# A change to a kernel

A Trainium2 kernel in raw Bass. Each change is traced through the code before it is run; then its result is given, and at the end why.

## The inputs

The reference program's inputs, by name, type and shape:

~~~text
x: float32 [2, 256, 128]
ctx_1024: float32 [2, 512, 128]
g_xattn: float32 [1]
g_ffn: float32 [1]
L0_xattn_Wq1: float32 [128, 512]
L0_xattn_Wk1: float32 [128, 512]
L0_xattn_Wv1: float32 [128, 512]
L0_xattn_Wk2: float32 [128, 512]
L0_xattn_Wv2: float32 [128, 512]
L0_xattn_Wo: float32 [512, 128]
L0_xattn_bo: float32 [128]
L0_ffn_gate_w: float32 [128, 8]
L0_ffn_gate_b: float32 [8]
L0_ffn_w1: float32 [8, 128, 512]
L0_ffn_b1: float32 [8, 512]
L0_ffn_w2: float32 [8, 512, 128]
L0_ffn_b2: float32 [8, 128]
L0_ffn_ws1: float32 [128, 512]
L0_ffn_bs1: float32 [512]
L0_ffn_ws2: float32 [512, 128]
L0_ffn_bs2: float32 [128]
~~~

## The kernel

This version passes the check below. Parts that the changes do not touch are left out, as marked.

~~~python
from contextlib import ExitStack
from math import log
import concourse.bass as bass
from concourse import mybir
F32 = mybir.dt.float32
F16 = mybir.dt.float16
ALU = mybir.AluOpType
ACT = mybir.ActivationFunctionType
AX_X = mybir.AxisListType.X
P = 128
B = 2
T1 = 256
T2 = 512
D = 128
HEADS = 8
DH = 64
INNER = HEADS * DH
PAIRS = HEADS // 2
KEYS = T1 + T2
KT = KEYS // P
QT = T1 // P
NT = B * QT
NH = B * HEADS
E = 8
NE = E + 1
HID = 512
HC = HID // P
NW = 6
WK2, WK1, WQ, WV2, WV1, WO = range(NW)
# ... lines 30 to 32 left out
S_ACTV = 64.0
# ... lines 34 to 39 left out
PICKED = 3.0e38
KT2 = 2
UPP = KT // KT2
NPAIR = B * PAIRS
NU = NPAIR * UPP
RINGP = 7
# ... lines 46 to 49 left out
NF = B * NE
STEPS = FFN0 + NF + 4
BIAS_STEP = 13
EARLY = 5
EARLY_HI_STEP = (4, 6, 8, 10)
EARLY_LO_STEP = (6, 8, 10, 12)
# ... lines 56 to 66 stand in the diff
    p, c = divmod(s - CHUNK0, UPP)
    return (p, c) if 0 <= p < NPAIR else None
def shift_of(s):
    p, r = divmod(s + 1, UPP)
# ... lines 71 to 96 stand in the diff
ITEMS = [it for it, _ in PLACED]
# ... lines 98 to 108 stand in the diff
def items_at(s):
    if s >= 0:
        return late_items(s - 1)
    return [n for r in range(CHUNK0, 0) for n in late_items(r)] if s == -1 else []
def banks_of(n):
    return {BANK[n], BANK[n] + 1} if ITEMS[n][0] == "k" else {BANK[n]}
# ... lines 115 to 120 left out
LO_LAST = NU - 1
# ... lines 122 to 126 left out
    return sum(1 for m in SPLIT_HID if m <= k)
def plan_misc():
    uses = []
    for s in range(STEPS):
        if s == BIAS_STEP:
            uses.append(("b1", 0))
        for b, t in tail_of(s):
            uses.append((t, b))
    return {u: n for n, u in enumerate(uses)}
MISC = plan_misc()
def same_bank_before(use):
    return max([n + 1 for u, n in MISC.items() if n < MISC[use] and (u in IN_BANK6) == (use in IN_BANK6)], default=0)
def block_kernel(nc, x, ctx_in, g_xattn, g_ffn, Wq1, Wk1, Wv1, Wk2, Wv2, Wo, bo,
                 gate_w, gate_b, w1, b1, w2, b2, ws1, bs1, ws2, bs2, out):
    stack = ExitStack()
    with stack:
        def sb(name, shape, dt):
            return stack.enter_context(nc.sbuf_tensor(name, shape, dt))
        def sem(name):
            return stack.enter_context(nc.semaphore(name))
        x_sb = sb("x_sb", [P, NT, D], F32)
# ... lines 148 to 151 left out
        wa = sb("wa", [P, NW, 512], F32)
# ... lines 153 to 155 left out
        kflat = k_both[:, 0, :, :, :].rearrange("p a h n -> p (a h n)")
        hid = prob
        hid_hi = kflat[:, 0:HB * HC * T1].rearrange("p (u n) -> p u n", u=HB)
        hid_lo = kflat[:, HB * HC * T1:2 * HB * HC * T1].rearrange("p (u n) -> p u n", u=HB)
        ctx_sb = [wf[:, b, E - 1, :, :].rearrange("p a n -> p (a n)").bitcast(F32).rearrange("p (t d) -> p t d", d=D)
                  for b in range(B)]
# ... lines 162 to 178 stand in the diff
        x2h = sb("x2h", [P, 2, NT * P], F16)
        zeros = sb("zeros", [P, 256], F16)
        ident = sb("ident", [P, P], F32)
        b1_rows = sb("b1_rows", [NE * HC, P], F32)
        b1T = sb("b1T", [P, NE * HC], F32)
        b2_rows = sb("b2_rows", [NE, D], F32)
        gw = sb("gw", [P, E], F32)
        gb = sb("gb", [P, E], F32)
# ... lines 187 to 193 stand in the diff
        rstd = sb("rstd", [P, 2 * NT], F32)
        c_mhalf = sb("c_mhalf", [P, 2 * NT], F32)
        c_sw = sb("c_sw", [P, 1], F32)
        c_e = sb("c_e", [P, QT], F32)
        logit = sb("logit", [P, NT, 2 * E], F32)
        top8 = sb("top8", [P, NT, 8], F32)
# ... lines 200 to 202 left out
        first = sb("first", [P, NT, E], F32)
# ... lines 204 to 212 left out
        banks = stack.enter_context(nc.psum_tensor("banks", [P, 8, 512], F32))
        def span(first, n):
            return banks[:, first:first + 2, :].rearrange("p a n -> p (a n)")[:, 0:n]
        def max_bank(p, c):
            return 2 if (p, c) == (0, 1) else 0
# ... lines 218 to 225 stand in the diff
        ld_x = [sem(f"ld_x{b}") for b in range(B)]
        ld_small, ld_bo, ld_rows = sem("ld_small"), sem("ld_bo"), sem("ld_rows")
        ld_ctx = [sem(f"ld_ctx{b}") for b in range(B)]
        ld_w = [sem(f"ld_w{w}") for w in range(NW)]
        ld_f = [sem(f"ld_f{j}") for j in range(NE)]
        zeros_ready = sem("zeros_ready")
        consts = sem("consts")
# ... lines 233 to 239 left out
        item_ps = sem("item_ps")
        item_hi, item_lo = sem("item_hi"), sem("item_lo")
# ... lines 242 to 245 left out
        nmax_done = sem("nmax_done")
        shift_ps = sem("shift_ps")
        shift_done = sem("shift_done")
# ... lines 249 to 251 left out
        pl_done = sem("pl_done")
        pd_done = sem("pd_done")
        pv_ps = sem("pv_ps")
        o_done = sem("o_done")
        misc_ps = sem("misc_ps")
        misc_hi = sem("misc_hi")
        misc_done = sem("misc_done")
# ... lines 259 to 272 left out
        x_d = x.rearrange("b (t p) d -> b p t d", p=P)
        ctx_d = ctx_in.rearrange("b (t p) d -> b p t d", p=P)
# ... lines 275 to 282 left out
        def wait_hi(engine, item):
            if item in HI_BY_DVE:
                engine.wait_ge(q0_hi, HI_BY_DVE.index(item) + 1)
            else:
                engine.wait_ge(item_hi, EVICTED.index(item) + 1)
        def wait_lo(engine, item):
            if item in LO_BY_POOL:
                engine.wait_ge(item_pl, LO_BY_POOL.index(item) + 1)
            else:
                engine.wait_ge(item_lo, LO_BY_DVE.index(item) + 1)
        def wait_read(engine, item):
            if item in LO_BY_POOL:
                engine.wait_ge(item_raw, LO_BY_POOL.index(item) + 1)
            elif item in LO_BY_DVE:
                engine.wait_ge(item_lo, LO_BY_DVE.index(item) + 1)
# ... lines 298 to 309 stand in the diff
            kind = item[0]
            if kind == "k":
# ... lines 312 to 321 stand in the diff
            if item[0] == "v":
                return ap.rearrange("p (h d) -> p h d", d=DH)
            return ap
        def raw_of(item):
            return prob[:, RAW_SLOT[item], 0:KEYS if item[0] == "k" else INNER]
        block = stack.enter_context(nc.Block())
        @block.sync
        def _(sp):
            def load_a(w):
                if w == WO:
                    sp.dma_start(wa[:, w, :].rearrange("p (c n) -> p c n", n=D),
                                 Wo.rearrange("(c p) n -> p c n", p=P)).then_inc(ld_w[w], 16)
                else:
                    sp.dma_start(wa[:, w, :], w_d[w]).then_inc(ld_w[w], 16)
            def load_f(j):
                e = EORDER[j]
                slot = ring_f(j)
                src1, src2 = (ws1, ws2) if e == E else (w1[e], w2[e])
                if j >= RING:
                    sp.wait_ge(y_ps, j - RING + 1)
# ... lines 342 to 352 stand in the diff
            sp.dma_start(gb[:, :], gate_b.partition_broadcast(P)).then_inc(ld_rows, 16)
            sp.dma_start(gw[:, :], gate_w).then_inc(ld_rows, 16)
            sp.dma_start(b1_rows[0:E * HC, :], b1.rearrange("e (c p) -> (e c) p", p=P)).then_inc(ld_rows, 16)
            sp.dma_start(b1_rows[E * HC:, :], bs1.rearrange("(c p) -> c p", p=P)).then_inc(ld_rows, 16)
            sp.dma_start(b2_rows[0:E, :], b2).then_inc(ld_rows, 16)
            sp.dma_start(b2_rows[E:, :], bs2.rearrange("(a n) -> a n", a=1)).then_inc(ld_rows, 16)
            for j in range(1, NE):
                load_f(j)
            sp.wait_ge(y_done, QT * NE)
            sp.dma_start(out_d[0], acc[:, 0:QT, :]).then_inc(stored, 16)
            for t in range(QT):
                sp.wait_ge(y_done, QT * (NF - 1) + t + 1)
                sp.dma_start(out_d[1][:, t, :], acc[:, QT + t, :]).then_inc(stored, 16)
            sp.wait_ge(stored, 16 * (1 + QT))
        @block.gpsimd
        def _(pool):
            n = 0
            def link(ins):
                nonlocal n
                n += 1
                ins.then_inc(pool_chain, 1)
                pool.wait_ge(pool_chain, n)
            nc.gpsimd.memset(c_mhalf[:, :], -0.5).then_inc(consts, 1)
            link(nc.gpsimd.memset(ident[:, :], 0.0))
            nc.gpsimd.affine_select(out=ident[:, :], in_=ident[:, :], compare_op=ALU.not_equal, fill=1.0,
                                    base=0, pattern=[[-1, P]], channel_multiplier=1).then_inc(consts, 1)
            pool.wait_ge(consts, 2)
            link(nc.gpsimd.memset(pick_q[:, :, :], 0.0))
            for half in range(2):
                link(nc.gpsimd.affine_select(out=pick_q[:, :, :], in_=pick_q[:, :, :], compare_op=ALU.not_equal,
                                             fill=1.0 / SHIFT_ROW, base=-DH * half, pattern=[[-1, QT], [0, P]],
                                             channel_multiplier=1))
            nc.gpsimd.memset(nmax[:, :, :], 0.0).then_inc(consts, 1)
            nc.gpsimd.memset(ones_row[:, :], SHIFT_ROW).then_inc(consts, 1)
            for b in range(B):
# ... lines 388 to 394 stand in the diff
            nc.gpsimd.memset(pick8[:, :, :], NONE).then_inc(consts, 1)
            nc.gpsimd.memset(comb[:, :, :], 1.0).then_inc(consts, 1)
            def early_hi(j):
                pool.wait_ge(ld_f[j], 32)
                n = early_part(j)
                nc.gpsimd.tensor_tensor(flat(wf[:, 0, EORDER[j], 0:n, :]), flat(ring_f(j)[:, 0:n, :]),
                                        c_sw[:, :].broadcast_to([P, n * 512]), ALU.mult).then_inc(e_hi, 1)
            def early_scaled(j):
                src = ring_f(j).rearrange("p a n -> p (a n)")
                pool.wait_ge(e_hi, j + 1)
                nc.gpsimd.tensor_tensor(src, src, c_sw[:, :].broadcast_to([P, 2 * 512]), ALU.mult).then_inc(e_scaled, 1)
# ... lines 406 to 411 left out
            def item_lo_of(item):
                hi, lo = item_halves(item)
                pool.wait_ge(item_raw, LO_BY_POOL.index(item) + 1)
                nc.gpsimd.tensor_tensor(lo, item_like(item, raw_of(item)), hi, ALU.subtract).then_inc(item_pl, 1)
            def add_bias():
                pool.wait_ge(tanh_done, 1)
                pool.wait_ge(ld_bo, 16)
                link(nc.gpsimd.tensor_scalar(bo_sb[:, :], bo_sb[:, :], gates[:, 2:3], None, ALU.mult))
# ... lines 420 to 431 stand in the diff
                                        p_hi[:, u % RINGP, :, :].rearrange("p a n -> p (a n)"),
                                        ALU.subtract).then_inc(pl_done, 1)
            for i in range(STEPS):
# ... lines 435 to 440 stand in the diff
                k = i - FFN0 - 1
                if k in SPLIT_HID:
                    pool.wait_ge(hh_done, hid_splits(k))
                    pool.wait_ge(hh_act, hid_splits(k))
                    nc.gpsimd.tensor_tensor(hid_lo[:, k % HB, :], hid[:, k % NHID, :], hid_hi[:, k % HB, :],
                                            ALU.subtract).then_inc(hl_done, 1)
                for b, s in tail_of(i - 1):
                    if s == TAIL_WO:
                        t = NT + QT * b
                        at = slice(QT * b, QT * b + QT)
                        pool.wait_ge(var_ready, B + b + 1)
# ... lines 452 to 455 left out
                        nc.gpsimd.tensor_tensor(away[:, 1, at], away[:, 0, at], rstd[:, t:t + QT],
                                                ALU.mult).then_inc(rstd_ready, 1)
                    if s == TAIL_GATE:
# ... lines 459 to 462 left out
                        for t in range(QT * b, QT * b + QT):
                            link(nc.gpsimd.tensor_scalar(first[:, t, :], logit[:, t, 0:E], top8[:, t, 0:1],
                                                         gexp[:, t:t + 1], ALU.is_equal, ALU.max))
                        link(nc.gpsimd.tensor_scalar(mask[:, at, :], marked[:, at, 0:E], PICKED, None, ALU.is_equal))
                        nc.gpsimd.tensor_tensor(first[:, at, :], first[:, at, :], mask[:, at, :],
# ... lines 468 to 477 stand in the diff
                act.wait_ge(tanh_done, 1)
                nc.scalar.activation(scales[:, 1:2], gates[:, 3:4], ACT.Copy, scale=1.0 / S_W).then_inc(scales_done, 1)
            def item_of(n):
                item = ITEMS[n]
# ... lines 482 to 491 left out
            def raw_item(item):
                n = ITEMS.index(item)
                act.wait_ge(item_hi, EVICTED.index(item) + 1)
                for m, other in enumerate(LO_BY_POOL[:LO_BY_POOL.index(item)]):
# ... lines 496 to 502 stand in the diff
                if ITEMS[n] in LO_BY_POOL:
                    raw_item(ITEMS[n])
            def exp_unit(u):
                act.wait_ge(score_ps, u + 1)
                if u >= RINGE:
                    act.wait_ge(pl_done, u - RINGE + 1)
                elif u in RAW_SLOT.values():
                    act.wait_ge(item_pl, max(m + 1 for m, it in enumerate(LO_BY_POOL) if RAW_SLOT[it] == u))
                nc.scalar.activation(prob[:, u % RINGE, :], units(u).rearrange("p a n -> p (a n)"), ACT.Exp,
                                     scale=DH ** -0.5 / S_SCORE).then_inc(exp_done, 1)
# ... lines 513 to 519 stand in the diff
                act.wait_ge(rstd_ready, B + b + 1)
                for t in range(QT * b, QT * b + QT):
                    nc.scalar.activation(xn[:, t, :], acc[:, t, :], ACT.Identity, bias=away[:, 1, t:t + 1],
                                         scale=rstd[:, NT + t:NT + t + 1]).then_inc(xn_ready, 1)
            def combine(b):
# ... lines 525 to 530 left out
                nc.scalar.activation(comb_g[:, tiles, :], comb[:, tiles, :], ACT.Identity,
                                     scale=gates[:, 3:4]).then_inc(comb_ready, 1)
                nc.scalar.activation(comb_s[:, tiles, :], comb[:, tiles, :], ACT.Identity,
                                     scale=scales[:, 1:2]).then_inc(comb_ready, 1)
            for i in range(CHUNK0, STEPS):
# ... lines 536 to 540 left out
                for b, s in tail_of(i - 1):
                    if s == TAIL_X:
                        act.wait_ge(misc_ps, MISC[(s, b)] + 1)
                        nc.scalar.activation(x2h[:, 0, b * T1:(b + 1) * T1], misc[:, 0:T1], ACT.Copy,
                                             scale=S_ACTV).then_inc(misc_hi, 1)
                if 0 <= i < NU:
                    exp_unit(i)
                    make_hi(i)
                for n in late_items(i):
# ... lines 550 to 555 stand in the diff
                if 0 <= k < NF:
                    e = EORDER[k % NE]
                    if k < 2:
                        act.wait_ge(pl_done, NU - 2 + k)
                    elif k == 2:
                        act.wait_ge(pd_done, 1)
# ... lines 562 to 571 left out
                    if k in SPLIT_HID:
                        act.wait_ge(y_ps, k - HB + 1)
                        act.wait_ge(gelu_done, HC * (k + 1))
                        cols = slice(HC // 2 * T1, HC * T1)
# ... lines 576 to 587 left out
        def _(dve):
            n_chain = 0
            n_mhi = 0
            def mark(ins):
                nonlocal n_chain
                n_chain += 1
                ins.then_inc(dve_chain, 1)
            def settle():
                dve.wait_ge(dve_chain, n_chain)
            def link(ins):
                mark(ins)
                settle()
            def row_statistics(src, first, tiles):
# ... lines 601 to 603 left out
                for t in range(tiles):
                    last = nc.vector.bn_aggr(mv[:, first + t, :], stats[:, first + t, :])
# ... lines 606 to 614 left out
            def normalise_rows(src, first, tiles, phase):
                dve.wait_ge(rstd_ready, phase)
                for t in range(tiles):
                    nc.vector.tensor_scalar(xn[:, (first + t) % NT, :], src[:, t, :], mv[:, first + t, 0:1],
                                            rstd[:, first + t:first + t + 1], ALU.subtract,
                                            ALU.mult).then_inc(xn_ready, 1)
            def item_of(n):
# ... lines 622 to 625 left out
                hi, lo = item_halves(item)
                nc.vector.scalar_tensor_tensor(out=lo, in0=item_like(item, item_out(n)), scalar=S_ACTV, in1=hi,
                                               op0=ALU.mult, op1=ALU.subtract).then_inc(item_lo, 1)
            nc.vector.memset(zeros[:, :], 0.0).then_inc(zeros_ready, 1)
# ... lines 630 to 638 stand in the diff
            def part_max(p, c):
                dve.wait_ge(max_ps, UPP * p + c + 1)
                if c < QT:
                    first = max_bank(p, c)
                    src, dst = banks[:, first:first + 2, :], part[:, p % 2, 0, :, c]
# ... lines 644 to 646 left out
            def whole_max(p):
                if p == 0:
                    dve.wait_ge(consts, 4)
                dve.wait_ge(part_done, UPP * (p + 1))
# ... lines 651 to 653 left out
            def shift_out(p):
                dve.wait_ge(shift_ps, p + 1)
                if p >= 2:
                    dve.wait_ge(score_ps, UPP * (p - 1))
                nc.vector.scalar_tensor_tensor(
# ... lines 659 to 673 stand in the diff
            def gate_sums(b):
                tiles = slice(QT * b, QT * b + QT)
                dve.wait_ge(gate_done, b + 1)
                link(nc.vector.tensor_reduce(gsum[:, tiles], first[:, tiles, :], AX_X, ALU.add))
                nc.vector.reciprocal(gtop[:, tiles, 0], gsum[:, tiles]).then_inc(gate_sum, 1)
            def tail(b, s):
                nonlocal n_mhi
                tiles = slice(QT * b, QT * b + QT)
                cols = slice(b * T1, (b + 1) * T1)
                dve.wait_ge(misc_ps, MISC[(s, b)] + 1)
# ... lines 684 to 692 stand in the diff
                        out=acc[:, tiles, :].rearrange("p t d -> p (t d)"), in0=misc[:, 0:QT * D],
                        scalar=gates[:, 2:3], in1=x_sb[:, tiles, :].rearrange("p t d -> p (t d)"),
                        op0=ALU.mult, op1=ALU.add).then_inc(misc_done, 1)
                    dve.wait_ge(misc_done, MISC[(s, b)] + 1)
                    row_statistics(acc[:, tiles, :], NT + QT * b, QT)
# ... lines 698 to 700 left out
                elif s == TAIL_GATE:
                    nc.vector.tensor_tensor(logit[:, tiles, 0:E], misc[:, 0:QT * E].rearrange("p (t e) -> p t e", e=E),
                                            gb[:, :].unsqueeze(1).broadcast_to([P, QT, E]),
                                            ALU.add).then_inc(misc_done, 1)
                    dve.wait_ge(misc_done, MISC[(s, b)] + 1)
# ... lines 706 to 709 left out
                    for t in range(QT * b, QT * b + QT):
                        last = nc.vector.match_replace(marked[:, t, :], pick8[:, t, :], logit[:, t, :], PICKED)
# ... lines 712 to 734 left out
            for i in range(CHUNK0, STEPS):
                k = i - FFN0 - 1
                if k in SPLIT_HID:
                    dve.wait_ge(y_ps, k - HB + 1)
                    dve.wait_ge(gelu_done, HC * k + HC // 2)
                    cols = slice(0, HC // 2 * T1)
                    nc.vector.tensor_copy(hid_hi[:, k % HB, cols], hid[:, k % NHID, cols]).then_inc(hh_done, 1)
# ... lines 742 to 746 left out
                for b in range(B):
                    if i == COMB_STEP[b]:
                        gate_sums(b)
                if i - 1 == LO_LAST:
                    last_lo(LO_LAST)
# ... lines 752 to 759 stand in the diff
                    if c == UPP - 1:
                        whole_max(p)
                if i < 0:
                    for n in items_at(i):
# ... lines 764 to 794 left out
        def _(pe):
# ... lines 796 to 805 left out
            pe.wait_ge(consts, 2)
            def read_out(n, banks):
                for m in sorted({last_in(n, bank) for bank in banks} - {None}):
                    wait_read(pe, ITEMS[m])
            def item_of(n):
                item = ITEMS[n]
                kind = item[0]
                dst = item_out(n)
                read_out(n, banks_of(n))
                if kind == "tx":
                    if item[1] == 0:
                        keep_warm(WARM_LAYERNORM, 6)
                    for t in range(QT):
                        pe.wait_ge(xn_ready, QT * item[1] + t + 1)
                        last = nc.tensor.transpose(dst[:, t * P:(t + 1) * P], xn[:, QT * item[1] + t, :], ident[:, :])
                elif kind == "tc":
                    b = item[1]
                    pe.wait_ge(ld_ctx[b], 16)
                    for t in range(T2 // P):
                        last = nc.tensor.transpose(dst[:, t * P:(t + 1) * P], ctx_sb[b][:, t, :],
                                                   ident[:, :])
                elif kind == "k":
                    _, b, p = item
                    pair = slice(p * P, (p + 1) * P)
                    pe.wait_ge(ld_w[WK2], 16)
                    wait_hi(pe, ("tc", b))
                    nc.tensor.matmul(dst[:, 0:T2], wa[:, WK2, pair], cT[:, b * T2:(b + 1) * T2], start=True, stop=True)
                    pe.wait_ge(ld_w[WK1], 16)
# ... lines 834 to 841 stand in the diff
                    last = nc.tensor.matmul(dst, wa[:, WQ, pair], xT[:, rows], start=True, stop=True)
                else:
                    _, b, t = item
                    if t < T2 // P:
                        pe.wait_ge(ld_w[WV2], 16)
                        wait_hi(pe, ("tc", b))
                        last = nc.tensor.matmul(dst, cT[:, ctx_cols(b, t)], wa[:, WV2, :], start=True, stop=True)
                    else:
                        pe.wait_ge(ld_w[WV1], 16)
                        wait_hi(pe, ("tx", b))
                        at = b * T1 + (t - T2 // P) * P
                        last = nc.tensor.matmul(dst, xT[:, at:at + P], wa[:, WV1, :], start=True, stop=True)
                last.then_inc(item_ps, 1)
            for n in range(len(PRE)):
                item_of(n)
            def q_of(p, half, hl, cols):
                b, pp = divmod(p, PAIRS)
                return q_nat[DH * half:DH * half + DH, hl, b, pp, cols]
            def k_of(p, half, hl, cols):
                b, pp = divmod(p, PAIRS)
                return k_nat[DH * half:DH * half + DH, hl, b, pp, cols]
            def max_chunk(p, c):
                b, pp = divmod(p, PAIRS)
# ... lines 865 to 873 left out
                else:
                    pe.wait_ge(part_done, UPP * p + c)
                if c < QT:
                    for half in range(2):
                        last = nc.tensor.matmul(banks[:, max_bank(p, c) + half, :], q_of(p, half, 0, slice(c * P, c * P + P)),
                                                k_of(p, half, 0, slice(0, T2)), start=True, stop=True)
                else:
                    for q in range(QT):
                        for half in range(2):
                            last = nc.tensor.matmul(banks[:, half, q * T1:(q + 1) * T1],
                                                    q_of(p, half, 0, slice(q * P, q * P + P)),
                                                    k_of(p, half, 0, slice(T2, KEYS)), start=True, stop=True)
# ... lines 886 to 893 stand in the diff
                b, pp = divmod(p, PAIRS)
                if score_before(u) > 0:
                    pe.wait_ge(exp_done, score_before(u))
                else:
                    read_out(NI, [2 + 2 * score_buf(u), 3 + 2 * score_buf(u)])
# ... lines 899 to 912 left out
                if third == 0:
                    wait_lo(pe, q_item(b, pp))
# ... lines 915 to 917 left out
                if u == 0:
                    pe.wait_ge(consts, 5)
                if third == 0:
                    pe.wait_ge(shift_done, p + 1)
                for n, half, cols, keys in tiles:
                    rows = slice(DH * half, DH * half + DH)
                    last = nc.tensor.matmul(dst[:, half, cols], ones_row[rows, :], shift[rows, p % 2, :],
# ... lines 925 to 977 stand in the diff
                        last = nc.tensor.transpose(misc[:, q * P:(q + 1) * P], xn[:, QT * b + q, :], ident[:, :])
                elif s == TAIL_GATE:
                    pe.wait_ge(ld_rows, 96)
                    for q in range(QT):
                        at = b * T1 + q * P
                        last = nc.tensor.matmul(misc[:, q * E:(q + 1) * E], x2T[:, at:at + P], gw[:, :],
                                                start=True, stop=True)
                elif s == TAIL_COMB:
                    pe.wait_ge(comb_ready, 2 * (b + 1))
                    for q in range(QT):
                        last = nc.tensor.transpose(tail_bank(b, s)[0:NE, q * P:(q + 1) * P], comb[:, QT * b + q, :],
                                                   ident[:, :])
                else:
                    for q in range(QT):
                        at = b * T1 + q * P
                        last = nc.tensor.matmul(tail_bank(b, s)[:, q * D:(q + 1) * D], combT[:, at:at + P], b2_rows[:, :],
                                                start=True, stop=True)
                last.then_inc(misc_ps, 1)
            for i in range(CHUNK0, STEPS):
# ... lines 997 to 999 left out
                if 0 <= k < NF:
# ... lines 1001 to 1013 left out
                    if k % NE == 0:
                        pe.wait_ge(misc_done, MISC[(TAIL_X, b)] + 1)
                    tok = slice(b * T1, (b + 1) * T1)
                    for c in range(HC):
                        cols = slice(c * P, (c + 1) * P)
                        last = three(span(2 * (k % 2), HC * T1)[:, c * T1:(c + 1) * T1],
                                     (wf[:, 0, e, 0, cols], wf[:, 1, e, 0, cols]),
                                     (x2h[:, 0, tok], x2h[:, 1, tok]))
# ... lines 1022 to 1028 stand in the diff
                    max_chunk(*chunk_of(i))
                for n in late_items(i):
                    item_of(n)
                if i == -2:
                    pe.wait_ge(part_done, 2)
                    keep_warm(WARM_STEP, 2)
                k = i - FFN0 - 2
                if 0 <= k < NF:
# ... lines 1037 to 1046 left out
                    for q in range(QT):
                        for c in range(HC):
                            at = c * T1 + q * P
                            cols = slice(c * P, (c + 1) * P)
                            if k in FULL32:
                                last = nc.tensor.matmul(banks[:, 4 + k % 2, q * D:(q + 1) * D],
# ... lines 1053 to 1055 left out
                            last = three(banks[:, 4 + k % 2, q * D:(q + 1) * D],
# ... lines 1057 to 1089 left out
~~~

## The check

Each version is built for the chip and then run in the instruction-level simulator with its race detector on. The run must end, and the outputs must be finite and agree with the reference within bounds. A version can fail by a data race, a semaphore race, a deadlock, NaN or inf, wrong values, a read of memory that it has not written, or a refusal by the build. The simulator fills memory that was never written with NaN and refuses most reads of bytes that still belong to an earlier tile.

## Change 1, to the kernel above

~~~diff
--- before.py
+++ after.py
@@ -56,11 +56,11 @@
 W1_STEP = {5: FFN0, 6: FFN0 + 1, 7: FFN0 + 4, 8: FFN0 + 5}
 W2_STEP = {2: FFN0 + 2, 3: FFN0 + 3, 4: FFN0 + 6, 5: FFN0 + 7, 6: FFN0 + 8, 7: FFN0 + 9, 8: FFN0 + 10}
 W1_LATE, W2_LATE = list(W1_STEP), list(W2_STEP)
-TAIL_O0, TAIL_O1, TAIL_WO, TAIL_X, TAIL_GATE, TAIL_COMB, TAIL_B2 = TAIL_STAGES = range(7)
-TAIL_STEP = [dict(zip(TAIL_STAGES, (16, 17, 19, 22, 23, 28, 29))),
-             dict(zip(TAIL_STAGES, (27, 27, 28, 31, 32, 36, 37)))]
+TAIL_WO, TAIL_X, TAIL_GATE, TAIL_COMB, TAIL_B2 = TAIL_STAGES = range(5)
+TAIL_STEP = [dict(zip(TAIL_STAGES, (18, 21, 22, 28, 29))),
+             dict(zip(TAIL_STAGES, (28, 31, 32, 36, 37)))]
 COMB_STEP = [26, 35]
-IN_BANK6 = [(TAIL_O1, 1), (TAIL_COMB, 0), (TAIL_B2, 0)]
+IN_BANK6 = [(TAIL_COMB, 0), (TAIL_B2, 0)]
 def tail_of(s):
     return [(b, t) for b in range(B) for t in TAIL_STAGES if TAIL_STEP[b][t] == s]
 def chunk_of(s):
@@ -71,26 +71,26 @@
     return p if r == 0 and 0 <= p < NPAIR else None
 def values_of(s):
     if s >= NU + 1:
-        return NH - 2 + s - (NU + 1) if s <= NU + 2 else None
+        return (NPAIR - 1, s - (NU + 1)) if s <= NU + 2 else None
     p, r = divmod(s - (UPP + 2), UPP)
-    return 2 * p + r if p >= 0 and r < 2 and p < NPAIR - 1 else None
-PRE = [(("tc", 0), 0), (("tx", 0), 2), (("k", 0, 0), 4), (("q0", 0), 7), (("tx", 1), 6)]
+    return (p, r) if p >= 0 and r < 2 and p < NPAIR - 1 else None
+PRE = [(("tc", 0), 0), (("tx", 0), 2), (("k", 0, 0), 4), (("qh", 0, 0), 7), (("tx", 1), 6)]
 LATE = {
-    -3: [(("v", 0, 0), 7), (("k", 0, 1), 4)],
-    -2: [(("q", 1), 7)],
-    0: [(("k", 0, 2), 4)],
-    1: [(("q", 2), 7), (("v", 0, 1), 4)],
-    2: [(("v", 0, 2), 5), (("v", 0, 3), 7)],
-    3: [(("v", 0, 4), 4), (("v", 0, 5), 7)],
-    4: [(("k", 0, 3), 4), (("q", 3), 7)],
-    5: [(("tc", 1), 7)],
-    6: [(("k", 1, 0), 4)],
-    7: [(("q0", 1), 7), (("v", 1, 0), 4)],
-    8: [(("k", 1, 1), 4)],
-    9: [(("v", 1, 1), 7), (("v", 1, 2), 4)],
-    10: [(("v", 1, 3), 7), (("v", 1, 4), 5)],
+    -3: [(("v", 0, 0), 6), (("k", 0, 1), 4)],
+    -2: [(("qh", 0, 1), 7)],
+    0: [(("k", 0, 2), 4), (("v", 0, 1), 6)],
+    1: [(("q", 2), 6), (("v", 0, 2), 4)],
+    2: [(("v", 0, 3), 5), (("v", 0, 4), 6)],
+    3: [(("v", 0, 5), 4), (("q", 3), 6)],
+    4: [(("k", 0, 3), 4)],
+    5: [(("tc", 1), 4)],
+    6: [(("k", 1, 0), 4), (("qh", 1, 0), 7)],
+    7: [(("v", 1, 0), 4)],
+    8: [(("k", 1, 1), 4), (("qh", 1, 1), 7)],
+    9: [(("v", 1, 1), 4), (("v", 1, 2), 5)],
+    10: [(("v", 1, 3), 4), (("v", 1, 4), 5)],
     11: [(("k", 1, 2), 4)],
-    12: [(("v", 1, 5), 7)],
+    12: [(("v", 1, 5), 4)],
     13: [(("k", 1, 3), 4)],
 }
 PLACED = PRE + [it for s in sorted(LATE) for it in LATE[s]]
@@ -98,11 +98,11 @@
 BANK = [bank for _, bank in PLACED]
 NI = len(ITEMS)
 WARM_START, WARM_LAYERNORM, WARM_STEP = 14, 9, 12
-HI_BY_DVE = [("q0", 0)]
+HI_BY_DVE = [("qh", 0, 0)]
 LO_BY_POOL = [("k", 0, 0), ("v", 0, 0), ("k", 0, 1)]
 RAW_SLOT = {("k", 0, 0): 2, ("v", 0, 0): 1, ("k", 0, 1): 2}
 EVICTED = [it for it in ITEMS if it not in HI_BY_DVE]
-LO_BY_DVE = [it for it in ITEMS if it[0] in ("k", "q", "q0", "v") and it not in LO_BY_POOL]
+LO_BY_DVE = [it for it in ITEMS if it[0] in ("k", "q", "qh", "v") and it not in LO_BY_POOL]
 def late_items(s):
     n = len(PRE) + sum(len(LATE[r]) for r in LATE if r < s)
     return list(range(n, n + len(LATE.get(s, []))))
@@ -162,17 +162,17 @@
         qo = sb("qo", [P, 2, NT, INNER], F16)
         q_nat = qo[:, :, :, :].rearrange("p a (b t) n -> p a b (t n)", b=B).rearrange(
             "p a b (h n) -> p a b h n", h=PAIRS)
-        oT = kflat.bitcast(F32)[:, 0:NT * INNER].rearrange("p (t n) -> p t n", t=NT)
         pick_q = sb("pick_q", [P, QT, P], F32)
         ones_row = sb("ones_row", [P, P], F16)
         shift = sb("shift", [P, 2, T1], F16)
         part = sb("part", [P, 2, 2, 2, QT], F32)
         nmax = sb("nmax", [P, 2, P], F32)
-        v_hi = sb("v_hi", [P, B * KT, HEADS, DH + 1], F16)
+        v_hi = sb("v_hi", [P, B * KT, HEADS, DH], F16)
         v_lo = sb("v_lo", [P, B * KT, HEADS, DH], F16)
         p_hi = sb("p_hi", [P, RINGP, 2, KT2 * T1], F16)
         p_lo = sb("p_lo", [P, RINGP, 2, KT2 * T1], F16)
-        o_sb = sb("o_sb", [P, NT, INNER], F32)
+        oT = sb("oT", [P, B, PAIRS, T1], F32)
+        ones_keys = sb("ones_keys", [P, DH], F16)
         xn = sb("xn", [P, NT, D], F32)
         acc = sb("acc", [P, NT, D], F32)
         x2T = sb("x2T", [P, NT * P], F32)
@@ -187,7 +187,7 @@
         bo_sb = sb("bo_sb", [P, D], F32)
         gates = sb("gates", [P, 4], F32)
         scales = sb("scales", [P, 2], F32)
-        rsum = sb("rsum", [P, NH, QT], F32)
+        rsum = sb("rsum", [P, 2, T1], F32)
         stats = sb("stats", [P, 2 * NT, 6], F32)
         mv = sb("mv", [P, 2 * NT, 2], F32)
         vare = sb("vare", [P, 2 * NT], F32)
@@ -218,8 +218,9 @@
         def units(u):
             first = 2 + 2 * score_buf(u)
             return banks[:, first:first + 2, :]
-        o_ps = banks[:, 6, 0:QT * (DH + 1)].rearrange("p (q d) -> p q d", q=QT)
-        shift_ps_rows = banks[:, 6, 512 - P:]
+        o_ps = banks[:, 6, 0:T1]
+        sum_ps = banks[:, 6, T1:2 * T1]
+        shift_ps_rows = banks[:, 7, 512 - P:]
         misc = banks[:, 7, :]
         def tail_bank(b, s):
             return banks[:, 6, :] if (s, b) in IN_BANK6 else misc
@@ -298,12 +299,12 @@
             else:
                 engine.wait_ge(item_hi, EVICTED.index(item) + 1)
         def q_item(b, p):
-            return ("q", p) if p > 0 else ("q0", b)
+            return ("q", p) if p > 1 else ("qh", b, p)
         def ctx_cols(b, t):
             return slice(b * T2 + t * P, b * T2 + (t + 1) * P)
         def item_out(n):
             kind = ITEMS[n][0]
-            if kind in ("q0", "tx"):
+            if kind in ("qh", "tx"):
                 return banks[:, BANK[n], 0:T1]
             return span(BANK[n], KEYS) if kind == "k" else banks[:, BANK[n], :]
         def item_halves(item):
@@ -312,10 +313,10 @@
                 return [k_nat[:, a, item[1], item[2], :] for a in range(2)]
             if kind == "q":
                 return [q_nat[:, a, :, item[1], :] for a in range(2)]
-            if kind == "q0":
-                return [q_nat[:, a, item[1], 0, :] for a in range(2)]
+            if kind == "qh":
+                return [q_nat[:, a, item[1], item[2], :] for a in range(2)]
             t = item[1] * KT + item[2]
-            return [v_hi[:, t, :, 0:DH], v_lo[:, t, :, :]]
+            return [v_hi[:, t, :, :], v_lo[:, t, :, :]]
         def item_like(item, ap):
             if item[0] == "q":
                 return ap.rearrange("p (b n) -> p b n", b=B)
@@ -342,11 +343,16 @@
                 sp.dma_start(slot[:, 0, :], src1).then_inc(ld_f[j], 16)
                 sp.dma_start(slot[:, 1, :].rearrange("p (c n) -> p c n", n=D),
                              src2.rearrange("(c p) n -> p c n", p=P)).then_inc(ld_f[j], 16)
-            for b in range(B):
-                sp.dma_start(x_sb[:, QT * b:QT * b + QT, :], x_d[b]).then_inc(ld_x[b], 16)
-            for w in (WK2, WK1, WQ, WV2):
+            sp.dma_start(x_sb[:, 0:QT, :], x_d[0]).then_inc(ld_x[0], 16)
+            sp.dma_start(ctx_sb[0], ctx_d[0]).then_inc(ld_ctx[0], 16)
+            load_a(WK2)
+            sp.dma_start(x_sb[:, QT:, :], x_d[1]).then_inc(ld_x[1], 16)
+            for w in (WK1, WQ, WV2):
                 load_a(w)
             load_f(0)
+            sp.dma_start(gates[:, 0:1], g_xattn.partition_broadcast(P)).then_inc(ld_small, 16)
+            sp.dma_start(gates[:, 1:2], g_ffn.partition_broadcast(P)).then_inc(ld_small, 16)
+            sp.dma_start(bo_sb[:, :], bo.partition_broadcast(P)).then_inc(ld_bo, 16)
             load_a(WV1)
             sp.dma_start(ctx_sb[1], ctx_d[1]).then_inc(ld_ctx[1], 16)
             load_a(WO)
@@ -388,7 +394,7 @@
                 at = slice(QT * b, QT * b + QT)
                 pool.wait_ge(var_ready, b + 1)
                 nc.gpsimd.tensor_tensor(rstd[:, at], vare[:, at], c_mhalf[:, at], ALU.pow).then_inc(rstd_ready, 1)
-            nc.gpsimd.memset(v_hi[:, :, :, DH:DH + 1], S_ACTV).then_inc(consts, 1)
+            nc.gpsimd.memset(ones_keys[:, :], S_ACTV).then_inc(consts, 1)
             link(nc.gpsimd.memset(c_sw[:, :], S_W))
             link(nc.gpsimd.memset(c_e[:, :], 2.718281828459045))
             nc.gpsimd.memset(logit[:, :, :], NONE).then_inc(consts, 1)
@@ -420,12 +426,11 @@
                 pool.wait_ge(xn_ready, NT)
                 for t in range(NT):
                     nc.gpsimd.tensor_tensor(x_sb[:, t, :], x_sb[:, t, :], bo_sb[:, :], ALU.add).then_inc(xb_done, 1)
+            item_lo_of(("k", 0, 0))
+            early_hi(0)
+            item_lo_of(("v", 0, 0))
             add_bias()
-            item_lo_of(("k", 0, 0))
-            item_lo_of(("v", 0, 0))
-            early_hi(0)
             item_lo_of(("k", 0, 1))
-            early_scaled(0)
             def prob_lo(u):
                 pool.wait_ge(ph_act, u + 1)
                 nc.gpsimd.tensor_tensor(p_lo[:, u % RINGP, :, :].rearrange("p a n -> p (a n)"), prob[:, u % RINGE, :],
@@ -435,6 +440,8 @@
                 if 0 <= i - 1 < LO_LAST:
                     prob_lo(i - 1)
                 if i == 1:
+                    early_scaled(0)
+                if i == 2:
                     early_lo(0)
                 if i in EARLY_HI_STEP:
                     early_hi(EARLY_HI_STEP.index(i) + 1)
@@ -468,10 +475,6 @@
                                                 ALU.mult).then_inc(gate_done, 1)
         @block.scalar
         def _(act):
-            act.dma_start(ctx_sb[0], ctx_d[0]).then_inc(ld_ctx[0], 16)
-            act.dma_start(gates[:, 0:1], g_xattn.partition_broadcast(P)).then_inc(ld_small, 16)
-            act.dma_start(gates[:, 1:2], g_ffn.partition_broadcast(P)).then_inc(ld_small, 16)
-            act.dma_start(bo_sb[:, :], bo.partition_broadcast(P)).then_inc(ld_bo, 16)
             def tanh_gates():
                 act.wait_ge(ld_small, 32)
                 nc.scalar.activation(gates[:, 2:4], gates[:, 0:2], ACT.Tanh).then_inc(tanh_done, 1)
@@ -496,7 +499,6 @@
                     if RAW_SLOT[other] == RAW_SLOT[item]:
                         act.wait_ge(item_pl, m + 1)
                 nc.scalar.activation(raw_of(item), item_out(n), ACT.Copy, scale=S_ACTV).then_inc(item_raw, 1)
-            tanh_gates()
             for n in range(len(PRE)):
                 if ITEMS[n] not in HI_BY_DVE:
                     item_of(n)
@@ -513,7 +515,7 @@
             def make_hi(u):
                 act.wait_ge(exp_done, u + 1)
                 if u >= RINGP:
-                    act.wait_ge(pv_ps, 2 * QT * ((u - RINGP) // UPP + 1))
+                    act.wait_ge(pv_ps, 2 * ((u - RINGP) // UPP + 1))
                 nc.scalar.activation(p_hi[:, u % RINGP, :, :].rearrange("p a n -> p (a n)"), prob[:, u % RINGE, :],
                                      ACT.Copy).then_inc(ph_act, 1)
             def normal_rows(b):
@@ -550,6 +552,7 @@
                     item_of(n)
                     if ITEMS[n] == ("v", 0, 0):
                         raw_item(ITEMS[n])
+                        tanh_gates()
                 if i == -2:
                     raw_item(("k", 0, 1))
                 k = i - FFN0
@@ -630,9 +633,8 @@
             for b in range(B):
                 dve.wait_ge(ld_x[b], 16)
                 row_statistics(x_sb[:, QT * b:QT * b + QT, :], QT * b, QT)
-            for b in range(B):
                 normalise_rows(x_sb[:, QT * b:QT * b + QT, :], QT * b, QT, b + 1)
-            n = ITEMS.index(("q0", 0))
+            n = ITEMS.index(("qh", 0, 0))
             dve.wait_ge(item_ps, n + 1)
             nc.vector.tensor_scalar(item_halves(ITEMS[n])[0], item_out(n), S_ACTV, None, ALU.mult).then_inc(q0_hi, 1)
             item_of(n)
@@ -659,15 +661,11 @@
                     out=shift[:, p % 2, :].rearrange("p (q n) -> p q n", q=QT),
                     in0=shift_ps_rows.unsqueeze(1).broadcast_to([P, QT, P]), scalar=SHIFT_P * SHIFT_ROW,
                     in1=pick_q[:, :, :], op0=ALU.add, op1=ALU.mult).then_inc(shift_done, 1)
-            def reciprocals(j):
-                dve.wait_ge(pv_ps, QT * (j + 1))
-                mark(nc.vector.reciprocal(rsum[:, j, :], o_ps[:, :, DH]))
-            def normalise(j):
-                b, h = divmod(j, HEADS)
-                settle()
-                nc.vector.tensor_tensor(o_sb[:, QT * b:QT * b + QT, h * DH:(h + 1) * DH], o_ps[:, :, 0:DH],
-                                        rsum[:, j, :].unsqueeze(2).broadcast_to([P, QT, DH]),
-                                        ALU.mult).then_inc(o_done, 1)
+            def normalise(p):
+                b, pp = divmod(p, PAIRS)
+                dve.wait_ge(pv_ps, 2 * (p + 1))
+                link(nc.vector.reciprocal(rsum[:, p % 2, :], sum_ps))
+                nc.vector.tensor_tensor(oT[:, b, pp, :], o_ps, rsum[:, p % 2, :], ALU.mult).then_inc(o_done, 1)
             def lo_of_misc(dst, hi, n, src=misc):
                 nc.vector.scalar_tensor_tensor(out=dst, in0=src[:, 0:n], scalar=S_ACTV, in1=hi, op0=ALU.mult,
                                                op1=ALU.subtract).then_inc(misc_done, 1)
@@ -684,9 +682,7 @@
                 if s == TAIL_X:
                     n_mhi += 1
                     dve.wait_ge(misc_hi, n_mhi)
-                if s in (TAIL_O0, TAIL_O1):
-                    nc.vector.tensor_copy(oT[:, QT * b + s, :], tail_bank(b, s)).then_inc(misc_done, 1)
-                elif s == TAIL_WO:
+                if s == TAIL_WO:
                     dve.wait_ge(xb_done, NT)
                     dve.wait_ge(tanh_done, 1)
                     nc.vector.scalar_tensor_tensor(
@@ -752,8 +748,9 @@
                 if shift_of(i) is not None:
                     shift_out(shift_of(i))
                 if values_of(i) is not None:
-                    reciprocals(values_of(i))
-                    normalise(values_of(i))
+                    p, part_of = values_of(i)
+                    if part_of == 1:
+                        normalise(p)
                 if chunk_of(i) is not None:
                     p, c = chunk_of(i)
                     part_max(p, c)
@@ -834,8 +831,8 @@
                     wait_hi(pe, ("tx", b))
                     last = nc.tensor.matmul(dst[:, T2:KEYS], wa[:, WK1, pair], xT[:, b * T1:(b + 1) * T1],
                                             start=True, stop=True)
-                elif kind in ("q", "q0"):
-                    pair = slice(item[1] * P, (item[1] + 1) * P) if kind == "q" else slice(0, P)
+                elif kind in ("q", "qh"):
+                    pair = slice(item[-1] * P, (item[-1] + 1) * P)
                     rows = slice(0, B * T1) if kind == "q" else slice(item[1] * T1, (item[1] + 1) * T1)
                     pe.wait_ge(ld_w[WQ], 16)
                     wait_hi(pe, ("tx", B - 1 if kind == "q" else item[1]))
@@ -886,8 +883,6 @@
                 last.then_inc(max_ps, 1)
             def shift_row(p):
                 pe.wait_ge(nmax_done, p + 1)
-                if p == 0:
-                    read_out(NI, [6])
                 nc.tensor.transpose(shift_ps_rows, nmax[:, p % 2, :], ident[:, :]).then_inc(shift_ps, 1)
             def scores(u):
                 p, third = divmod(u, UPP)
@@ -925,53 +920,57 @@
                                             start=False, stop=(n == KT2 - 1))
                 last.then_inc(score_ps, 1)
             def bank_free(use):
+                if use in IN_BANK6:
+                    pe.wait_ge(o_done, NPAIR)
                 if same_bank_before(use) > 0:
                     pe.wait_ge(misc_done, same_bank_before(use))
                 elif use not in IN_BANK6:
                     read_out(NI, [7])
-            def values(j):
-                p, half = divmod(j, 2)
-                b, h = divmod(j, HEADS)
-                if j == 0:
-                    read_out(NI, [6])
-                else:
-                    pe.wait_ge(o_done, j)
-                if h == 0:
-                    for t in range(KT):
-                        if ("v", b, t) in LO_BY_POOL or t == KT - 1:
-                            wait_lo(pe, ("v", b, t))
-                for q in range(QT):
-                    for t in range(KT):
-                        u = UPP * p + t // KT2
-                        if half == 0 and q == 0 and t % KT2 == 0:
-                            if u == LO_LAST:
-                                pe.wait_ge(pd_done, 1)
-                            else:
-                                pe.wait_ge(pl_done, u + 1)
-                        cols = slice(t % KT2 * T1 + q * P, t % KT2 * T1 + q * P + P)
-                        vh, vl = v_hi[:, b * KT + t, h, :], v_lo[:, b * KT + t, h, :]
-                        ph, pl = p_hi[:, u % RINGP, half, cols], p_lo[:, u % RINGP, half, cols]
-                        nc.tensor.matmul(o_ps[:, q, :], ph, vh, start=(t == 0), stop=False, skip_group_check=True)
-                        nc.tensor.matmul(o_ps[:, q, 0:DH], ph, vl, start=False, stop=False, skip_group_check=True)
-                        last = nc.tensor.matmul(o_ps[:, q, :], pl, vh, start=False, stop=(t == KT - 1),
-                                                skip_group_check=True)
-                    last.then_inc(pv_ps, 1)
+            def values(p, part_of):
+                b, pp = divmod(p, PAIRS)
+                if part_of == 0:
+                    if p == 0:
+                        read_out(NI, [6])
+                    else:
+                        pe.wait_ge(o_done, p)
+                    if pp == 0:
+                        for t in range(KT):
+                            if ("v", b, t) in LO_BY_POOL or t == KT - 1:
+                                wait_lo(pe, ("v", b, t))
+                elif p == 0:
+                    pe.wait_ge(consts, 6)
+                for t in range(KT):
+                    u = UPP * p + t // KT2
+                    if part_of == 0 and t % KT2 == 0:
+                        if u == LO_LAST:
+                            pe.wait_ge(pd_done, 1)
+                        else:
+                            pe.wait_ge(pl_done, u + 1)
+                    cols = slice(t % KT2 * T1, (t % KT2 + 1) * T1)
+                    probs = p_hi[:, u % RINGP, :, cols], p_lo[:, u % RINGP, :, cols]
+                    first, last_one = t == 0, t == KT - 1
+                    if part_of == 0:
+                        terms = (v_hi, 0, first, False), (v_lo, 0, False, False), (v_hi, 1, False, last_one)
+                        for v, hl, start, stop in terms:
+                            for half in range(2):
+                                last = nc.tensor.matmul(o_ps[DH * half:DH * half + DH, :], v[:, b * KT + t, 2 * pp + half, :],
+                                                        probs[hl][:, half, :], start=start, stop=stop)
+                    else:
+                        for hl in range(2):
+                            for half in range(2):
+                                last = nc.tensor.matmul(sum_ps[DH * half:DH * half + DH, :], ones_keys[:, :],
+                                                        probs[hl][:, half, :], start=first and hl == 0,
+                                                        stop=last_one and hl == 1)
+                last.then_inc(pv_ps, 1)
             def tail(b, s):
                 bank_free((s, b))
-                if s in (TAIL_O0, TAIL_O1):
-                    pe.wait_ge(o_done, HEADS * (b + 1))
-                    for c in range(INNER // P):
-                        last = nc.tensor.transpose(tail_bank(b, s)[:, c * P:(c + 1) * P],
-                                                   o_sb[:, QT * b + s, c * P:(c + 1) * P], ident[:, :])
-                elif s == TAIL_WO:
+                if s == TAIL_WO:
                     pe.wait_ge(ld_w[WO], 16)
-                    pe.wait_ge(misc_done, MISC[(TAIL_O1, b)] + 1)
+                    pe.wait_ge(o_done, PAIRS * (b + 1))
                     for q in range(QT):
-                        t = QT * b + q
-                        for c in range(INNER // P):
-                            cols = slice(c * P, (c + 1) * P)
-                            last = nc.tensor.matmul(misc[:, q * D:(q + 1) * D], oT[:, t, cols], wa[:, WO, cols],
-                                                    start=(c == 0), stop=(c == INNER // P - 1))
+                        for c in range(PAIRS):
+                            last = nc.tensor.matmul(misc[:, q * D:(q + 1) * D], oT[:, b, c, q * P:(q + 1) * P],
+                                                    wa[:, WO, c * P:(c + 1) * P], start=(c == 0), stop=(c == PAIRS - 1))
                 elif s == TAIL_X:
                     pe.wait_ge(xn_ready, NT + QT * (b + 1))
                     for q in range(QT):
@@ -1022,7 +1021,7 @@
                         if c % 2 == 1:
                             last.then_inc(h_ps, 1)
                 if values_of(i) is not None:
-                    values(values_of(i))
+                    values(*values_of(i))
                 if shift_of(i) is not None:
                     shift_row(shift_of(i))
                 if chunk_of(i) is not None:
~~~

### Trace

1. Hunks in order.
- Tail stages: `TAIL_O0`, `TAIL_O1` removed, steps moved, `IN_BANK6` keeps `TAIL_COMB`, `TAIL_B2` of batch 0.
- `values_of` returns `(p, part)`; `PRE` and `LATE` get new banks; `q0` becomes `qh` for pairs 0 and 1.
- `oT` becomes its own tensor; `v_hi` loses its ones column; `ones_keys` new; `o_sb` gone; `rsum` is `[P, 2, T1]`.
- Bank 6 holds `o_ps` and `sum_ps`; `shift_ps_rows` moves to bank 7, columns 384 to 511, inside `misc`.
- `q_item`, `item_out`, `item_halves` follow `qh`.
- Sync queue takes over the four ScalarE loads.
- GpSimd: `ones_keys` memset; preamble reordered; `early_scaled(0)` at step 1, `early_lo(0)` at step 2.
- ScalarE: `tanh_gates()` moved after `("v", 0, 0)`; `make_hi` waits `pv_ps` at two per pair.
- VectorE: statistics and normalise in one loop; `normalise(p)` per pair; the O0/O1 copies go.
- TensorE: `shift_row` loses `read_out(NI, [6])`; `bank_free` gains an `o_done` wait; `values` and `TAIL_WO` rewritten.

2. Schedule. `UPP` = 3, `NPAIR` = 8, `NU` = 24. `shift_of(s)` is pair p at s = 3p − 1: steps −1, 2, 5, 8, 11, 14, 17, 20. `values(p, r)` runs at 3p + 5 + r for p below 7 (5/6 up to 23/24), and pair 7 at 25 and 26. `MISC` order: `b1` at 13 (index 0), WO0 at 18 (1), X0 at 21 (2), GATE0 at 22 (3).

3. `pv_ps` and `o_done`. Each `values` call increments `pv_ps` once, so pair p ends at 2(p + 1), which is what `normalise` waits for. `make_hi(7)` reuses slot 0 and waits for 2, issued at step 6; `make_hi(23)` waits 2·(16 // 3 + 1) = 12, pair 5 at step 21. `o_done` counts pairs: WO0 waits 4 (pair 3, step 15), WO1 waits 8 (step 26, tail at 28). The counts agree.

4. Bank 6 accumulation. Does the `start` of `sum_ps` spoil `o_ps`? The Trainium skill, page "PSUM — Partial Sum Buffer", says a first matmul clears written-bits over the bank and its quadrants but keeps the data. The `o_ps` group stops before part 1 starts, so its sums survive. The halves are partitions 0–63 and 64–127, different quadrants, each with its own `start`. All matmuls contract over 128 partitions, one row tile. Part 0 of pair p waits `o_done` ≥ p, and both VectorE reads come before that increment through `link`. The last bank-6 item is `("q", 3)` at step 3, covered by `read_out(NI, [6])` at step 5. `consts` ≥ 6 is the `ones_keys` memset: `c_mhalf`, `ident`, `nmax`, `ones_row` give 4 and one further printed increment would make 5, with lines inside the range left out. `consts` 5 guards `ones_row`, and 6 is at or after the replaced memset, since `logit` follows on the same queue.

5. Bank 7 items against the shift transpose. `shift_row` now waits only `nmax_done`. Bank 7 holds `("qh", 0, 0)` in `PRE`, `("qh", 0, 1)` at −2, `("qh", 1, 0)` at 6 and `("qh", 1, 1)` at 8. On TensorE a step issues `values`, `shift_row`, `max_chunk`, then the late items.
- Step −1: `shift_row(0)` writes bank 7. The last readers of `("qh", 0, 1)` are ScalarE's hi eviction and VectorE's lo. VectorE handles `items_at(-1)` under `if i < 0`, after the chunk code in the same step. `shift_out(0)` is also at step −1 and precedes the chunk code, so `whole_max(0)` must fall at step −2 or earlier. Therefore `nmax_done` = 1 is raised before VectorE issues the lo read of `("qh", 0, 1)`.
- So the transpose at step −1 is not ordered after VectorE's lo read of `("qh", 0, 1)`, nor through `nmax_done` after ScalarE's read. In the passing version bank 7 held `("q", 1)` at −2 and the shift row lived in bank 6 behind `read_out`. The printed TensorE lines between the item and `shift_row(0)` are `pe.wait_ge(part_done, 2)` and `keep_warm`; neither names `item_lo`. The head of the step loop is left out.

6. A refinement of step 5 for VectorE. At step −1 VectorE issues `shift_out(0)`, which waits `shift_ps` ≥ 1, before the items of `items_at(-1)`. The lo read of `("qh", 0, 1)` therefore follows the transpose. It reads columns 0 to 255 and the transpose writes 384 to 511, so the data survives and that pair is ordered. ScalarE remains: its hi eviction of `("qh", 0, 1)` at step −2 reads bank 7 after `item_ps`. TensorE needs `wait_hi` on that item only in `max_chunk` for pair 1, which comes after `shift_row` in step −1. Nothing printed orders the transpose after that read. `shift_out(0)` on VectorE reads bank 7 as well, with no wait on `item_hi`. The same skill page states that two engines on one bank and quadrant collide even on disjoint columns, reads against reads included.

7. Step 8 repeats the pattern. TensorE issues `shift_row(3)` and then `("qh", 1, 1)` into bank 7. `read_out(n, {7})` waits only for the lo of `("qh", 1, 0)`, issued by VectorE near step 7. `shift_out(3)` reads bank 7 at VectorE's step 8, waiting on `shift_ps` ≥ 4. The item matmul waits for no `shift_done`; `scores` waits `shift_done` ≥ 4 only for unit 9. The matmul write and the VectorE read of bank 7 can overlap, and ScalarE's eviction of the item can overlap `shift_out(3)` too.

8. Tail uses of `misc`. WO0 at step 18 writes columns 0 to 255 of bank 7 after `shift_row(6)` at 17; `bank_free` waits `misc_done` only. `scores(18)` waits `shift_done` ≥ 7, and whether it precedes the tail in step 18 is in lines left out. `shift_row(7)` at 20 waits `nmax_done` ≥ 8, raised by VectorE at about step 19, near its WO0 read; the order there is also unprinted.

9. Remaining places. `qh` slices: `item[-1]` is the pair, `item[1]` the batch, output 256 columns. `oT[:, b, c, ...]` has the inner dimension on partitions and matches `wa[:, WO, ...]` chunk c. `add_bias` waits `tanh_done`, raised at ScalarE step −3; of GpSimd, `raw_item(("k", 0, 1))` at −2 needs only `item_pl` ≥ 1, issued first there, so no cycle forms. The VectorE loop waits `rstd_ready` per batch, matching GpSimd's loop. SBUF: `oT` replaces `o_sb` at 8192 bytes each; `rsum` grows 1920, `ones_keys` 128, `v_hi` shrinks 192; the total cannot be formed.

10. Weighing. Semaphore counts, shapes and the accumulation groups hold. The move of `shift_ps_rows` into bank 7, with no wait added, leaves the transpose at step −1 unordered against ScalarE's eviction of `("qh", 0, 1)`, and at step 8 leaves `shift_out(3)` unordered against the `("qh", 1, 1)` matmul. The columns are disjoint, so the fault is a bank conflict. The forecast is a data race on PSUM bank 7, first at step −1.

Verdict before the run: it fails with a data race (chance of passing: 27 in 100).

### Result

The version failed with a data race.

~~~text
PsumBankConflict: PSUM bank conflict (core 0): PE WRITE(banks) and the earlier Activation READ(banks) both use PSUM bank 7, partitions 0-31, and nothing orders them: the earlier instruction is Activation instruction #11 and engine PE is only synchronized with Activation instructions through #5.
Prior Instruction I-293 : ACT Activation wait:S[item_ps]>=8 out=[dt.float16@qo_set+256:[[4096, 128], [1, 256]]] in=[dt.float32@banks_set+3584:[[4096, 128], [1, 256]], 0, 64, 0] func=ActivationFunctionType.Copy  update:S[item_hi]++1
Current Instruction I-1210 :  PE Matmult wait:S[nmax_done]>=1 out=[dt.float32@banks_set+3968:[[4096, 128], [1, 128]]] in=[dt.float32@ident_set:[[128, 128], [1, 128]], dt.float32@nmax_set:[[256, 128], [1, 128]]] start_tensor_calc=True stop_tensor_calc=True is_transpose=True tile_size=(128, 128) tile_position=(0, 0)  update:S[shift_ps]++1
~~~

## Trying a fix

Steps 5 and 6 of the trace name this pair. I-293 is ScalarE's high-half eviction of `("qh", 0, 1)`, waiting on `item_ps` 8. I-1210 is the transpose in `shift_row(0)`, whose only wait is `nmax_done` 1. Step 7 names further unordered bank 7 users and step 8 some whose order it leaves open; waits for both are added here too.

~~~diff
--- before.py
+++ after.py
@@ -50,5 +50,5 @@
 NF = B * NE
 STEPS = FFN0 + NF + 4
-BIAS_STEP = 13
+BIAS_STEP = 12
 EARLY = 5
 EARLY_HI_STEP = (4, 6, 8, 10)
@@ -802,5 +802,8 @@
             keep_warm(WARM_START, 6)
             pe.wait_ge(consts, 2)
+            shifts = []
             def read_out(n, banks):
+                if 7 in banks and shifts:
+                    pe.wait_ge(shift_done, len(shifts))
                 for m in sorted({last_in(n, bank) for bank in banks} - {None}):
                     wait_read(pe, ITEMS[m])
@@ -884,4 +887,13 @@
             def shift_row(p):
                 pe.wait_ge(nmax_done, p + 1)
+                if p == 0:
+                    wait_hi(pe, ("qh", 0, 1))
+                elif p in (PAIRS - 1, PAIRS):
+                    wait_lo(pe, ("qh", 1, p - PAIRS + 1))
+                elif p == NPAIR - 1:
+                    pe.wait_ge(misc_done, MISC[(TAIL_WO, 0)] + 1)
+                elif UPP * p - 1 > BIAS_STEP:
+                    pe.wait_ge(misc_done, MISC[("b1", 0)] + 1)
+                shifts.append(p)
                 nc.tensor.transpose(shift_ps_rows, nmax[:, p % 2, :], ident[:, :]).then_inc(shift_ps, 1)
             def scores(u):
@@ -925,4 +937,5 @@
                 if same_bank_before(use) > 0:
                     pe.wait_ge(misc_done, same_bank_before(use))
+                    pe.wait_ge(shift_done, len(shifts))
                 elif use not in IN_BANK6:
                     read_out(NI, [7])
~~~

The first transpose now follows `item_hi`. It must not wait for `item_lo`, because VectorE issues that read after `shift_out(0)`. Later transposes wait for bank 7 readers, and later bank 7 writers wait for `shift_done`. Moving the bias to step 12 leaves its reader before the transpose at 14. The risks are a deadlock if left-out VectorE lines read later than supposed, and a fault hidden behind the first one. A pass is more likely than not. Chance of passing: 73 in 100.

The patched version passed the check.

The run confirms that the waits clear the reported conflict and build no deadlock; it was not run on a chip. It cures the fault and keeps the change. No run tested the bias move alone; it and the `misc_done` waits rest on a guess at left-out reader lines. "Later transposes wait for bank 7 readers" is too wide: `shift_row(1)` and `shift_row(2)` gain no wait. Step 8 left order open and proved no fault.

## Why change 1 failed

The rule, from the Trainium skill, "PSUM — Partial Sum Buffer": two engines must be ordered per bank and quadrant, even on disjoint columns. In the first kernel `("q", 1)` sat in bank 7 at −2, which was safe because the shift row was in bank 6, behind its own `read_out(NI, [6])`.

A chip is harmed whenever the two accesses overlap: that page gives status 1004 and wrong read data.

The trace in hindsight. Steps 5 and 6 found the reported pair, and step 6 decided it. Step 4 is false twice: "`consts` ≥ 6 is the `ones_keys` memset" (it is the fifth increment, `logit` the sixth, so 6 waits for one more than it needs), and "lines inside the range left out" (they stand in the diff). Step 1 is false in a small point: the banks of `PRE` do not change, only the name of one item does. Step 6's "only in `max_chunk`" rested on left-out lines; the message bears out the missing order. Steps 7 and 8 also leaned on unprinted loop lines. The failing run stopped before their pairs, so neither is confirmed; the patched version adds waits for both.

To carry over. When a small PSUM region moves into spare columns of another bank, list every access to that bank by step. For each two accesses by different engines that share a quadrant, ScalarE against VectorE and two reads included, find what orders one before the other. Disjoint columns do not separate engines within one bank and quadrant.
